# A change to a kernel

A Trainium2 kernel in raw Bass. Each change is traced through the code before it is run; then its result is given, and at the end why.

## The inputs

From the reference program:

~~~python
kernel_name = 'mk_perceiver_d1_seqx_r4_5c07e9'
~~~

The reference program's inputs, by name, type and shape:

~~~text
x: float32 [16, 64, 256]
ctx_1024: float32 [16, 256, 256]
L0_xattn_Wq: float32 [256, 256]
L0_xattn_Wk: float32 [256, 256]
L0_xattn_Wv: float32 [256, 256]
L0_attn_Wq: float32 [256, 256]
L0_attn_Wk: float32 [256, 256]
L0_attn_Wv: float32 [256, 256]
L0_attn_g_scale: float32 []
L0_ffn_gate_w: float32 [8, 256]
L0_ffn_lb_bias: float32 [8]
L0_ffn_expert_gate_w: float32 [8, 128, 256]
L0_ffn_expert_up_w: float32 [8, 128, 256]
L0_ffn_expert_down_w: float32 [8, 256, 128]
L0_ffn_shared_gate_w: float32 [256, 256]
L0_ffn_shared_up_w: float32 [256, 256]
L0_ffn_shared_down_w: float32 [256, 256]
~~~

## The kernel

This version passes the check below. Parts that the changes do not touch are left out, as marked.

~~~python
from contextlib import ExitStack
import concourse.bass as bass
from concourse import mybir
ALU = mybir.AluOpType
ACT = mybir.ActivationFunctionType
AX = mybir.AxisListType
F32 = mybir.dt.float32
F32R = mybir.dt.float32r
F16 = mybir.dt.float16
P = 128
D = 256
KC = D // P
BATCH = 16
SEQ = 64
CTX = 256
TOK = BATCH * SEQ
TILES = TOK // P
GB = P // SEQ
GK = GB * CTX
XH = 4
XD = D // XH
XP = XH // 2
SH = 16
SD = D // SH
SP_ = SH // 2
NE = 8
CH = 128
WARM_UP = 20
SHARED = 2
CHUNKS = SHARED + NE
WC = 2 * KC * CH + D
WEIGHT_PIECES = (slice(0, 2 * KC * CH), slice(2 * KC * CH, WC))
WBUF = 4
SELF_LO_ON_DVE = TILES - 2
EARLY = WBUF
HALF = TOK // 2
EPS_LN = 1e-5
EPS_NORM = 1e-12
XSCALE = float(XD) ** -0.5
LOG_LIFT = 2.0 ** 20
HALF_LOG = 6.931471805599453
LIFT = 8.317766166719343
PARTS = ((0, 0), (0, 1), (1, 0))
def step_of(c, half):
    return EARLY * half + c if c < EARLY else 2 * c + half
STEPS = [(c, half) for half in range(2) for c in range(EARLY)] + \
        [(c, half) for c in range(EARLY, CHUNKS) for half in range(2)]
def gate_up_banks(k):
    if k < EARLY:
        return (4, 5) if k % 2 == 0 else (2, 0)
    return (1, 3) if k % 2 == 0 else (0, 2)
def downs_through(c):
    return TILES * max(c, SHARED - 1)
def build(nc, x, ctx_t, w_cross, w_self, g_scale, gate_w, lb_bias, w_ffn, ident32, ident16, rank, out):
    with ExitStack() as ctx:
        def sb(name, shape, dt=F32):
            return ctx.enter_context(nc.sbuf_tensor(name, shape, dt))
        def sem(name):
            return ctx.enter_context(nc.semaphore(name))
# ... lines 60 to 71 left out
        xs = sb("xs", [P, TILES, D])
# ... lines 73 to 95 left out
        att = sb("att", [P, D])
# ... lines 97 to 107 left out
        kbd = sb("kbd", [P, SP_, GB, 2, SEQ], F16)
        vbd = [sb(f"vbd_{n}", [P, 3, GB, SP_, 2, SD + 1], F16) for n in ("hi", "lo")]
# ... lines 110 to 112 left out
        att2 = sb("att2", [P, D])
        et = sb("et", [NE, TOK])
        S = sb("S", [P, TILES, NE])
# ... lines 116 to 122 left out
        tally = sb("tally", [P, TILES, 2, NE])
# ... lines 124 to 126 left out
        wmean = sb("wmean", [P, NE])
        coef = sb("coef", [P, TILES, NE])
        wf_raw = [wx_raw[:, :, :, :].rearrange("p a c n -> p (a c n)")[:, n * WC:(n + 1) * WC] for n in range(2)]
        wf_own = [sb(f"wf_{n}", [P, 2, WC], F32R) for n in ("hi", "lo")]
        wf = [[wf_own[n][:, 0, :], wf_own[n][:, 1, :]]
              + [cx[n][:, u].rearrange("p c k -> p (c k)")[:, 0:WC] for u in range(2)] for n in range(2)]
        sg = p32[:, :, :, :].rearrange("p b m k -> p b (m k)")
        h32 = [sq[:, :], raw[:, :]]
        hh = [qbd[n][:, :, :, :].rearrange("p m b q -> p (m b q)").rearrange("p (u t) -> p u t", u=WBUF)
              for n in range(2)]
        ps = ctx.enter_context(nc.psum_tensor("ps", [P, 8, 512], F32))
        def bank(b):
            return ps[:, b, :]
        d_const, d_ident = sem("d_const"), sem("d_ident")
        d_x = [sem(f"d_x{n}") for n in range(2)]
        d_wx = [sem(f"d_wx{n}") for n in range(3)]
        d_ws = sem("d_ws")
        d_ctx = [sem(f"d_ctx{n}") for n in range(2)]
        d_wf = [sem(f"d_wf{n}") for n in range(2)]
        d_out = sem("d_out")
        zeroed, values_cleared = sem("zeroed"), sem("values_cleared")
        pool_veps = sem("pool_veps")
        rstd_ready = [sem(f"rstd{n}_ready") for n in range(3)]
        wx_hi, wx_lo = sem("wx_hi"), sem("wx_lo")
        ws_hi, ws_lo = sem("ws_hi"), sem("ws_lo")
        cx_hi, cx_lo = sem("cx_hi"), sem("cx_lo")
        wf_hi, wf_lo = sem("wf_hi"), sem("wf_lo")
# ... lines 154 to 164 left out
        gate_done, up_done, down_done = sem("gate_done"), sem("up_done"), sem("down_done")
# ... lines 166 to 168 left out
        k_hi, v_hi, pt_ready = sem("k_hi"), sem("v_hi"), sem("pt_ready")
# ... lines 170 to 181 left out
        k_lo, v_lo, sv_lo = sem("k_lo"), sem("v_lo"), sem("sv_lo")
        ss_sum, ss_ready = sem("ss_sum"), sem("ss_ready")
        rsum_ready, att_ready, x_cross = sem("rsum_ready"), sem("att_ready"), sem("x_cross")
        rsum2_ready, att2_ready, x_self = sem("rsum2_ready"), sem("att2_ready"), sem("x_self")
        qt_ready = sem("qt_ready")
        route = sem("route")
        tally_ready, coef_ready = sem("tally_ready"), sem("coef_ready")
        h_ready, h_lo, x_ffn = sem("h_ready"), sem("h_lo"), sem("x_ffn")
        SLOTS = TILES + 5
        def tile_of(slot, lag):
            g = slot - lag
            return g if 0 <= g < TILES else None
        block = ctx.enter_context(nc.Block())
        @block.sync
        def _(sp):
            def load_x(n):
                h = TILES // 2
                sp.dma_start(xs[:, n * h:(n + 1) * h, :],
                             x.rearrange("(t p) d -> p t d", p=P)[:, n * h:(n + 1) * h, :]).then_inc(d_x[n], 16)
            load_x(0)
            sp.dma_start(ctx_raw[0][:, :, :], ctx_t[0]).then_inc(d_ctx[0], 16)
            for n in (1, 0):
                sp.dma_start(wx_raw[:, n], w_cross[:, n]).then_inc(d_wx[n], 16)
            sp.dma_start(id32[:, :], ident32).then_inc(d_ident, 16)
            sp.dma_start(wx_raw[:, 2], w_cross[:, 2]).then_inc(d_wx[2], 16)
            load_x(1)
            for dst, src in ((id16[:, :], ident16), (rank_sb[:, :, :], rank),
                             (g_sb[:, :], g_scale), (bias_sb[:, :], lb_bias), (gate_raw[:, :, :], gate_w)):
                sp.dma_start(dst, src).then_inc(d_const, 16)
            def load_chunk(c):
                if c == 0:
                    sp.wait_ge(wx_lo, 3)
                if c >= 2:
                    sp.wait_ge(wf_lo, 2 * (c - 1))
                sp.dma_start(wf_raw[c % 2], w_ffn[c]).then_inc(d_wf[c % 2], 16)
            for g in range(1, TILES):
                if g == 2:
                    sp.dma_start(ws_raw[:, :, :], w_self).then_inc(d_ws, 16)
                if g in (4, 5):
                    load_chunk(g - 4)
                if g >= 2:
                    sp.wait_ge(cx_lo, g - 1)
                sp.dma_start(ctx_raw[g % 2][:, :, :], ctx_t[g]).then_inc(d_ctx[g % 2], 16)
            for c in range(2, CHUNKS):
                load_chunk(c)
            for n in range(TILES // 2):
                sp.wait_ge(x_ffn, downs_through(CHUNKS - 2) + 2 * n + 2)
                sp.dma_start(out.rearrange("(t p) d -> p t d", p=P)[:, 2 * n:2 * n + 2, :],
                             xs[:, 2 * n:2 * n + 2, :]).then_inc(d_out, 16)
            sp.wait_ge(d_out, 16 * (TILES // 2))
        @block.gpsimd
        def _(pool):
            def split_hi(dst, src):
                return pool.tensor_scalar(dst, src, 1.0, 0.0, ALU.mult, ALU.add)
            def inverse_std(n, g0, g1, stats_done):
                pool.wait_ge(ln_stats[n], stats_done)
                pool.tensor_scalar(veps[n][:, g0:g1], meanvar[n][:, g0:g1, 1], 1.0, EPS_LN, ALU.mult, ALU.add
                                   ).then_inc(pool_veps, 1)
                count["veps"] += 1
                pool.wait_ge(pool_veps, count["veps"])
                pool.tensor_tensor(rstd[n][:, g0:g1], veps[n][:, g0:g1], minus_half[:, 0:g1 - g0], ALU.pow
                                   ).then_inc(rstd_ready[n], g1 - g0)
            count = {"veps": 0}
            def context_hi(g):
                pool.wait_ge(d_ctx[g % 2], 16 * (g // 2 + 1))
                if g >= 2:
                    pool.wait_ge(v_done, (GK // P) * (g - 1))
                split_hi(cx[0][:, g % 2], ctx_raw[g % 2][:, :, :]).then_inc(cx_hi, 1)
            def context_lo(g):
                pool.wait_ge(cx_hi, g + 1)
                if g == 1:
                    pool.wait_ge(cx_lo, 1)
                pool.tensor_tensor(cx[1][:, g % 2], ctx_raw[g % 2][:, :, :], cx[0][:, g % 2].bitcast(F32),
                                   ALU.subtract).then_inc(cx_lo, 1)
            def chunk_hi(c, piece):
                if piece == 0:
                    pool.wait_ge(d_wf[c % 2], 16 * (c // 2 + 1))
                if c in (2, 3):
                    pool.wait_ge(v_done, (GK // P) * (TILES - 3 + c))
                if c >= WBUF:
                    pool.wait_ge(down_done, downs_through(c - WBUF)) if piece else \
                        pool.wait_ge(up_done, step_of(c - WBUF, 1) + 1)
                cols = WEIGHT_PIECES[piece]
                split_hi(wf[0][c % WBUF][:, cols], wf_raw[c % 2][:, cols]).then_inc(wf_hi, 1)
            def early_chunk(c):
                for piece, cols in enumerate(WEIGHT_PIECES):
                    chunk_hi(c, piece)
                    pool.wait_ge(wf_hi, 2 * c + piece + 1)
                    pool.tensor_tensor(wf[1][c % WBUF][:, cols], wf_raw[c % 2][:, cols],
                                       wf[0][c % WBUF][:, cols].bitcast(F32), ALU.subtract).then_inc(wf_lo, 1)
            def early_hidden_lo(k):
                c, half = STEPS[k]
                tokens = slice(half * HALF, (half + 1) * HALF)
                pool.wait_ge(s_done, GB * TILES)
                pool.wait_ge(h_hi, k + 1)
                pool.tensor_tensor(hh[1][:, c % WBUF, tokens], h32[k % 2],
                                   hh[0][:, c % WBUF, tokens].bitcast(F32), ALU.subtract).then_inc(h_lo, 1)
            def clear_queries(n, half):
                b = BATCH // 2
                pool.memset(qbd[n][:, :, half * b:(half + 1) * b, :].bitcast(F32), 0.0).then_inc(zeroed, 1)
            clear_queries(1, 0)
            context_hi(0)
            pool.wait_ge(const_ready, 1)
            inverse_std(0, 0, TILES // 2, TILES // 2)
            pool.memset(vx[1][:, :, :, :, XD:], 0.0).then_inc(zeroed, 1)
            pool.memset(vx[0][:, :, :, :, XD:], 1.0).then_inc(zeroed, 1)
            context_hi(1)
            context_lo(1)
            for n in range(2):
                clear_queries(n, 1)
            for n in range(2):
                pool.memset(gate_hl[n][:, :, :].bitcast(F32), 0.0).then_inc(zeroed, 1)
            inverse_std(0, TILES // 2, TILES, TILES)
            for i in range(SLOTS):
# ... lines 296 to 310 left out
                            pool.wait_ge(spv_done, g)
                        pool.tensor_tensor(sh[1][:, b], s32[:, b], sh[0][:, b], ALU.subtract).then_inc(s_lo, 1)
                if 2 <= i + 1 < TILES:
                    context_hi(i + 1)
                    context_lo(i + 1)
                if i == 1:
                    pool.memset(kbd[:, :, :, :, :].bitcast(F32), 0.0).then_inc(zeroed, 1)
                    for n in range(2):
                        pool.memset(vbd[n][:, :, :, :, :, :], 0.0).then_inc(values_cleared, 1)
                    pool.wait_ge(values_cleared, 2)
                    for j in range(2):
                        rows = slice(j * SEQ, (j + 1) * SEQ)
                        pool.memset(vbd[0][rows, :, :, :, j, SD:], 1.0).then_inc(values_cleared, 1)
                        pool.wait_ge(values_cleared, 3 + j)
                if TILES - 1 <= i < TILES + 2:
                    early_chunk(i - (TILES - 1))
                g = tile_of(i, 2)
                if g is not None:
                    pool.wait_ge(ss_ready, g + 1)
                    if g >= 2:
                        pool.wait_ge(unit_ready, g - 1)
                    pool.wait_ge(guess_ready, g + 1)
                    pool.tensor_tensor(newton[:, :], guess[:, :], guess[:, :], ALU.mult).then_inc(newton_step, 1)
                    pool.wait_ge(newton_step, 3 * g + 1)
                    pool.tensor_tensor(newton[:, :], newton[:, :], ssm[:, :], ALU.mult).then_inc(newton_step, 1)
                    pool.wait_ge(newton_step, 3 * g + 2)
                    pool.tensor_scalar(newton[:, :], newton[:, :], -0.5, 1.5, ALU.mult, ALU.add
# ... lines 338 to 350 left out
            for k in range(2, EARLY + 2):
                early_hidden_lo(k)
            chunk_hi(EARLY, 0)
            early_hidden_lo(EARLY + 2)
            chunk_hi(EARLY, 1)
            early_hidden_lo(EARLY + 3)
            for c in range(EARLY + 1, CHUNKS):
                for piece in range(2):
                    chunk_hi(c, piece)
        @block.scalar
        def _(act):
            def keys_hi(g, pairs=range(XP)):
                for m in pairs:
                    act.wait_ge(k_done, XP * g + m + 1)
                    act.copy(kt[0][:, m, :], bank(m)).then_inc(k_hi, 1)
            def values_hi(g):
                for n in range(2):
                    act.wait_ge(v_done, (GK // P) * g + 2 * n + 2)
                    act.copy(vx[0][:, g % 2, 2 * n:2 * n + 2, :, 0:XD],
                             bank(2 + n).rearrange("p (t h d) -> p t h d", t=2, h=XH)).then_inc(v_hi, 1)
            def gate_activation(k):
                act.wait_ge(gate_done, k + 1)
                if k == 0:
                    act.wait_ge(p_lo, GB * TILES)
                if k >= 2:
                    act.wait_ge(h_ready, k - 1)
                act.activation(sg[:, k % 2], bank(gate_up_banks(k)[0]), ACT.Silu).then_inc(sg_ready, 1)
            def hidden_hi(k):
                c, half = STEPS[k]
                act.wait_ge(h_ready, k + 1)
                if c >= WBUF:
                    act.wait_ge(down_done, downs_through(c - WBUF))
                act.copy(hh[0][:, c % WBUF, half * HALF:(half + 1) * HALF], h32[k % 2]).then_inc(h_hi, 1)
            def router_exp(n):
                act.wait_ge(logits_done, n + 1)
                act.activation(et[:, n * HALF:(n + 1) * HALF], bank(ROUTER_BANKS[n])[0:NE, :], ACT.Exp,
                               bias=bias_neg[:, 0:1], scale=-1.0).then_inc(et_ready, 1)
            def ln1_hi_part(n):
                act.wait_ge(ln1_turned, 2 * (n + 1))
                act.copy(lnt[0][:, :, n * 2 * P:(n + 1) * 2 * P].rearrange("p c (t m) -> p t c m", t=2),
                         bank(4 + n).rearrange("p (t c m) -> p t c m", t=2, c=KC)).then_inc(ln1_hi, 1)
            def queries_hi(half):
                if half == 0:
                    act.wait_ge(const_ready, 3)
                act.wait_ge(zeroed, 5 if half else 1)
                for m in range(XP):
                    act.wait_ge(q_done, 2 * half + m + 1)
                    src = bank(6 + m).rearrange("p (b q) -> p b q", q=SEQ)
                    for j in range(2):
                        rows = slice(j * XD, (j + 1) * XD)
                        act.activation(qbd[0][rows, m, half * 8:half * 8 + 8, j * SEQ:(j + 1) * SEQ], src[rows],
                                       ACT.Copy, scale=XSCALE).then_inc(q_hi, 1)
# ... lines 403 to 411 left out
            for i in range(SLOTS):
# ... lines 413 to 465 left out
                if g is not None:
# ... lines 467 to 471 left out
                    for j in range(2):
                        rows = slice(j * 4 * SD, (j + 1) * 4 * SD)
                        act.copy(kbd[rows, :, :, j, :], src[rows]).then_inc(kbd_ready, 1)
                g = tile_of(i, 2)
                if g is not None:
                    act.wait_ge(qkv_done, 2 * g + 1)
                    if g >= 1:
                        act.wait_ge(unit_ready, g)
                        act.wait_ge(ss_sum, g)
                    act.activation(sq[:, :], bank(0), ACT.Square).then_inc(sq_ready, 1)
                    act.copy(raw[:, :], bank(0)).then_inc(raw_ready, 1)
                    act.wait_ge(qkv_done, 2 * g + 2)
                    if g == 0:
                        act.wait_ge(values_cleared, 4)
                    for b in range(GB):
                        for j in range(2):
                            src = bank(6)[b * SEQ:(b + 1) * SEQ, 0:D].rearrange("p (a j d) -> p a j d", j=2, d=SD)
                            act.copy(vbd[0][j * SEQ:(j + 1) * SEQ, g % 3, b, :, j, 0:SD], src[:, :, j]
                                     ).then_inc(sv_hi, 1)
                    act.wait_ge(ss_ready, g + 1)
                    if g >= 1:
                        act.wait_ge(rnorm_ready, g)
                    act.activation(logs[:, :], ssm[:, :], ACT.Ln, scale=LOG_LIFT).then_inc(log_ready, 1)
                    act.wait_ge(log_ready, g + 1)
                    act.activation(guess[:, :], logs[:, :], ACT.Exp, scale=-0.5, bias=half_log[:, 0:1]
                                   ).then_inc(guess_ready, 1)
                if i == TILES + 3:
                    hidden_hi(2)
                    hidden_hi(3)
            router_exp(1)
            for c in range(CHUNKS):
                if c < EARLY:
                    gate_activation(step_of(c, 1))
                    hidden_hi(step_of(c, 1))
                else:
                    for half in range(2):
                        gate_activation(step_of(c, half))
                    for half in range(2):
                        hidden_hi(step_of(c, half))
        @block.vector
        def _(dve):
            count = {"route": 0}
            def normalize(n, g, dst, ready):
                dve.wait_ge(rstd_ready[n], g + 1)
                dve.wait_ge(ln_stats[n], g + 1)
                dve.tensor_scalar(dst, xs[:, g, :], meanvar[n][:, g, 0:1], rstd[n][:, g:g + 1],
                                  ALU.subtract, ALU.mult).then_inc(ready, 1)
            def weights_lo(k, n):
                dve.wait_ge(wx_hi, k + 1)
                dve.tensor_tensor(wx[1][:, n], wx_raw[:, n], wx[0][:, n].bitcast(F32), ALU.subtract
                                  ).then_inc(wx_lo, 1)
            def keys_lo(g, pairs=range(XP)):
                for m in pairs:
                    dve.wait_ge(k_hi, XP * g + m + 1)
                    dve.tensor_tensor(kt[1][:, m, :], bank(m), kt[0][:, m, :].bitcast(F32), ALU.subtract
                                      ).then_inc(k_lo, 1)
            def values_lo(g):
                for n in range(2):
                    dve.wait_ge(v_hi, 2 * g + n + 1)
                    view = (slice(None), g % 2, slice(2 * n, 2 * n + 2), slice(None), slice(0, XD))
                    dve.tensor_tensor(vx[1][view], bank(2 + n).rearrange("p (t h d) -> p t h d", t=2, h=XH),
                                      vx[0][view], ALU.subtract).then_inc(v_lo, 1)
            def context_lo(g):
                dve.wait_ge(cx_hi, g + 1)
                dve.tensor_tensor(cx[1][:, g % 2], ctx_raw[g % 2][:, :, :], cx[0][:, g % 2].bitcast(F32),
                                  ALU.subtract).then_inc(cx_lo, 1)
            def chunk_lo(c, piece):
                dve.wait_ge(wf_hi, 2 * c + piece + 1)
                dve.wait_ge(wf_lo, 2 * c + piece)
                dve.wait_ge(down_done, downs_through(c - WBUF)) if piece else \
                    dve.wait_ge(up_done, step_of(c - WBUF, 1) + 1)
                cols = WEIGHT_PIECES[piece]
                dve.tensor_tensor(wf[1][c % WBUF][:, cols], wf_raw[c % 2][:, cols],
                                  wf[0][c % WBUF][:, cols].bitcast(F32), ALU.subtract).then_inc(wf_lo, 1)
            def ln1_part(n):
                dve.wait_ge(ln1_hi, n + 1)
                cols = slice(n * 2 * P, (n + 1) * 2 * P)
                dve.tensor_tensor(lnt[1][:, :, cols].rearrange("p c (t m) -> p t c m", t=2),
                                  bank(4 + n).rearrange("p (t c m) -> p t c m", t=2, c=KC),
                                  lnt[0][:, :, cols].bitcast(F32).rearrange("p c (t m) -> p t c m", t=2),
                                  ALU.subtract).then_inc(ln1_lo, 1)
# ... lines 553 to 556 left out
            def stats_of_half(half):
                tiles = range(half * TILES // 2, (half + 1) * TILES // 2)
                dve.wait_ge(d_x[half], 16)
                for g in tiles:
                    dve.bn_stats(stats[0][:, g, :], xs[:, g, :]).then_inc(stat_ready[0], 1)
                dve.wait_ge(stat_ready[0], (half + 1) * TILES // 2)
                for g in tiles:
                    dve.bn_aggr(meanvar[0][:, g, :], stats[0][:, g, :]).then_inc(ln_stats[0], 1)
            def first_norm(g):
                if g >= 2:
                    dve.wait_ge(ln1_turned, g - 1)
                normalize(0, g, xn1[:, g % 2, :], xn1_ready)
            def queries_lo(half):
                for m in range(XP):
                    src = bank(6 + m).rearrange("p (b q) -> p b q", q=SEQ)
                    for j in range(2):
                        rows = slice(j * XD, (j + 1) * XD)
                        view = (rows, m, slice(half * 8, half * 8 + 8), slice(j * SEQ, (j + 1) * SEQ))
                        dve.wait_ge(q_hi, 4 * half + 2 * m + j + 1)
                        dve.scalar_tensor_tensor(out=qbd[1][view], in0=src[rows], scalar=XSCALE,
                                                 in1=qbd[0][view].bitcast(F32), op0=ALU.mult, op1=ALU.subtract
                                                 ).then_inc(q_lo, 1)
# ... lines 579 to 593 left out
            CROSS = (1, XH, XD, pv_done, rsum, rsum_ready, att, att_ready, x_cross)
            SELF = (2, SH, SD, spv_done, rsum2, rsum2_ready, att2, att2_ready, x_self)
            def row_sums(g, values, norm, heads, hd, done, rs, rs_ready, scaled, scaled_ready, x_done):
                dve.wait_ge(done, g + 1)
                dve.reciprocal(rs[:, g, :], values[:, :, hd]).then_inc(rs_ready, 1)
            def scale_values(g, values, norm, heads, hd, done, rs, rs_ready, scaled, scaled_ready, x_done):
                dve.wait_ge(rs_ready, g + 1)
                if g >= 1:
                    dve.wait_ge(x_done, g)
                dve.tensor_tensor(scaled[:, :].rearrange("p (h d) -> p h d", h=heads), values[:, :, 0:hd],
                                  rs[:, g, :].unsqueeze(2).to_broadcast([P, heads, hd]), ALU.mult
                                  ).then_inc(scaled_ready, 1)
            def add_values(g, values, norm, heads, hd, done, rs, rs_ready, scaled, scaled_ready, x_done):
                dve.wait_ge(scaled_ready, g + 1)
                dve.tensor_tensor(xs[:, g, :], xs[:, g, :], scaled[:, :], ALU.add).then_inc(x_done, 1)
            def first_stats(g, values, norm, heads, hd, done, rs, rs_ready, scaled, scaled_ready, x_done):
                dve.wait_ge(x_done, g + 1)
                dve.bn_stats(stats[norm][:, g, :], xs[:, g, :]).then_inc(stat_ready[norm], 1)
            def last_stats(g, values, norm, *rest):
                dve.wait_ge(stat_ready[norm], g + 1)
                dve.bn_aggr(meanvar[norm][:, g, :], stats[norm][:, g, :]).then_inc(ln_stats[norm], 1)
            def sum_of_squares(g):
                dve.wait_ge(sq_ready, g + 1)
                if g >= 1:
                    dve.wait_ge(ss_ready, g)
                dve.tensor_reduce(ss[:, :], sq[:, :].rearrange("p (h d) -> p h d", d=SD), AX.X, ALU.add
                                  ).then_inc(ss_sum, 1)
            def clamp_squares(g):
                dve.wait_ge(ss_sum, g + 1)
                if g >= 1:
                    dve.wait_ge(rnorm_ready, g)
                dve.tensor_scalar(ssm[:, :], ss[:, :], EPS_NORM ** 2, None, ALU.max).then_inc(ss_ready, 1)
            def self_value_lo(g, quarter):
                b, j = quarter // 2, quarter % 2
                if quarter == 0:
                    dve.wait_ge(sv_hi, 4 * (g + 1))
                src = bank(6)[b * SEQ:(b + 1) * SEQ, 0:D].rearrange("p (a j d) -> p a j d", j=2, d=SD)
                view = (slice(j * SEQ, (j + 1) * SEQ), g % 3, b, slice(None), j, slice(0, SD))
                dve.tensor_tensor(vbd[1][view], src[:, :, j], vbd[0][view], ALU.subtract).then_inc(sv_lo, 1)
            def negative_maxima(g, b):
                dve.wait_ge(s_done, GB * g + b + 1)
                dve.tensor_reduce(negmax[:, g, b, :], bank(4 + b).rearrange("p (m k) -> p m k", m=XP),
                                  AX.X, ALU.max, negate=True).then_inc(negmax_ready, 1)
            def self_probs_hi(g, b):
                dve.wait_ge(sexp_done, GB * g + b + 1)
                if g >= 1:
                    dve.wait_ge(spv_done, g)
                dve.tensor_copy(sh[0][:, b], s32[:, b]).then_inc(s_hi, 1)
            def self_probs_lo(g, b):
                dve.wait_ge(s_hi, GB * g + b + 1)
                dve.wait_ge(s_lo, GB * g + b)
                dve.tensor_tensor(sh[1][:, b], s32[:, b], sh[0][:, b], ALU.subtract).then_inc(s_lo, 1)
            def third_norm_lo(g):
                if g is not None:
                    cols = slice(g * P, (g + 1) * P)
                    dve.wait_ge(ln3_hi, g + 1)
                    dve.tensor_tensor(lnt[1][:, :, cols], bank(6)[:, 0:D].rearrange("p (c m) -> p c m", c=KC),
                                      lnt[0][:, :, cols].bitcast(F32), ALU.subtract).then_inc(ln3_lo, 1)
            def hidden(k):
                dve.wait_ge(sg_ready, k + 1)
                dve.wait_ge(up_done, k + 1)
                if k == 0:
                    dve.wait_ge(ss_sum, TILES)
                if k == 1:
                    dve.wait_ge(unit_ready, TILES)
                if k >= 2:
                    dve.wait_ge(h_hi, k - 1)
                    dve.wait_ge(h_lo, k - 1)
                dve.tensor_tensor(h32[k % 2], sg[:, k % 2], bank(gate_up_banks(k)[1]), ALU.mult
                                  ).then_inc(h_ready, 1)
            def hidden_lo(k):
                c, half = STEPS[k]
                tokens = slice(half * HALF, (half + 1) * HALF)
                dve.wait_ge(h_hi, k + 1)
                if k == 2 * EARLY:
                    dve.wait_ge(h_lo, k)
                dve.tensor_tensor(hh[1][:, c % WBUF, tokens], h32[k % 2],
                                  hh[0][:, c % WBUF, tokens].bitcast(F32), ALU.subtract).then_inc(h_lo, 1)
            def add_shared(half):
                for t in range(half * TILES // 2, (half + 1) * TILES // 2):
                    dve.wait_ge(down_done, 2 * (t // 2) + 2)
                    y = bank(4 + t % 4 // 2)[:, (t % 2) * D:(t % 2 + 1) * D]
                    dve.tensor_tensor(xs[:, t, :], y, xs[:, t, :], ALU.add).then_inc(x_ffn, 1)
            def add_expert(c):
                for t in range(TILES):
                    dve.wait_ge(down_done, downs_through(c - 1) + 2 * (t // 2) + 2)
                    dve.wait_ge(x_ffn, downs_through(c - 2) + t + 1 if c > SHARED else t + 1)
                    dve.scalar_tensor_tensor(out=xs[:, t, :], in0=bank(4 + t // 2)[:, (t % 2) * D:(t % 2 + 1) * D],
                                             scalar=coef[:, t, c - SHARED:c - SHARED + 1], in1=xs[:, t, :],
                                             op0=ALU.mult, op1=ALU.add).then_inc(x_ffn, 1)
            for i in range(SLOTS):
                rows, mine, cross, scores = tile_of(i, 3), tile_of(i, 5), tile_of(i, 2), tile_of(i, 1)
                def of_rows(step, *args):
                    if rows is not None:
                        step(rows, *args)
                def of_self(step):
                    if mine is not None:
                        step(mine, bank(3)[:, 0:SH * (SD + 1)].rearrange("p (h d) -> p h d", h=SH), *SELF)
                def of_cross(step):
                    if cross is not None:
                        step(cross, bank(2)[:, 0:XH * (XD + 1)].rearrange("p (h d) -> p h d", h=XH), *CROSS)
                def of_scores(b):
                    if scores is not None:
                        negative_maxima(scores, b)
# ... lines 698 to 733 left out
                if rows is not None:
                    dve.wait_ge(rnorm_ready, rows + 1)
                    dve.wait_ge(raw_ready, rows + 1)
                    if rows >= 1:
                        dve.wait_ge(stack_ready, 2 * rows)
                    dve.tensor_tensor(unit[:, :, :, :].rearrange("p a h d -> p (a h) d"),
                                      raw[:, :].rearrange("p (h d) -> p h d", d=SD),
# ... lines 741 to 761 left out
                    if g >= 1:
                        dve.wait_ge(ln3_turned, g)
                    normalize(2, g, xn3[:, :], xn3_ready)
                if i == 1:
                    first_norm(6)
                    first_norm(7)
                if 1 <= i < TILES:
                    keys_lo(i)
                if i == 1:
                    ln1_part(2)
                    ln1_part(3)
                g = tile_of(i, 3)
                if g is not None:
                    twice = [unit[:, a].unsqueeze(2).to_broadcast([P, SH, 2, SD]) for a in range(2)]
                    views = [stack[a][:, :, :, :].rearrange("p h (u w) d -> p h u w d", u=2) for a in range(2)]
                    his = [views[0][:, :, :, 0, :], views[1][:, :, 0, :, :]]
                    los = [views[0][:, :, :, 1, :], views[1][:, :, 1, :, :]]
                    dve.wait_ge(unit_ready, g + 1)
# ... lines 780 to 826 left out
            def step(ins):
                ins.then_inc(route, 1)
                count["route"] += 1
                dve.wait_ge(route, count["route"])
            def over_experts(a):
                return a[:, :].unsqueeze(2).to_broadcast([P, TILES, NE])
            def over_tiles(a):
                return a[:, :].unsqueeze(1).to_broadcast([P, TILES, NE])
            def pick_first(src, best, hot):
                step(dve.tensor_reduce(best[:, :], src[:, :, :], AX.X, ALU.max))
                step(dve.tensor_tensor(r1[:, :, :], src[:, :, :], over_experts(best), ALU.is_equal))
                step(dve.tensor_tensor(r1[:, :, :], r1[:, :, :], rank_sb[:, :, :], ALU.mult))
                step(dve.tensor_reduce(pick[:, :], r1[:, :, :], AX.X, ALU.max))
                step(dve.tensor_tensor(hot[:, :, :], r1[:, :, :], over_experts(pick), ALU.is_equal))
# ... lines 841 to 858 left out
            step(dve.tensor_tensor(r1[:, :, :], S[:, :, :], tally[:, :, 1, :], ALU.mult))
            dve.tensor_tensor(tally[:, :, 0, :], r1[:, :, :], over_experts(rden), ALU.mult).then_inc(tally_ready, 1)
            add_shared(1)
            chunk_lo(4, 1)
            dve.wait_ge(tally_done, 1)
            step(dve.tensor_reduce(total[:, :], bank(7)[:, 0:TILES * 2 * NE].rearrange("p (t e) -> p e t", t=TILES),
                                   AX.X, ALU.add))
            step(dve.tensor_scalar(cnt[:, :], total[:, NE:], 1.0, None, ALU.max))
            step(dve.reciprocal(rcnt[:, :], cnt[:, :]))
            step(dve.tensor_tensor(wmean[:, :], total[:, 0:NE], rcnt[:, :], ALU.mult))
            step(dve.tensor_tensor(coef[:, :, :], tally[:, :, 1, :], over_tiles(wmean), ALU.mult))
            for c in range(SHARED, CHUNKS):
                if c + 3 < CHUNKS:
                    for piece in range(2):
                        chunk_lo(c + 3, piece)
                if c + 2 < CHUNKS:
                    for half in range(2):
                        hidden(step_of(c + 2, half))
                    for half in range(2):
                        hidden_lo(step_of(c + 2, half))
                add_expert(c)
        @block.tensor
        def _(pe):
            def product(dst, lhs, rhs, k):
                n = 0
                for c in range(k):
                    for a, b in PARTS:
                        mm = pe.matmul(dst, lhs(a, c), rhs(b, c), start=(n == 0), stop=(n == 3 * k - 1))
                        n += 1
                return mm
            def key_pair(m, g):
                product(bank(m), lambda a, c: wx[a][:, 1, c, m * P:(m + 1) * P],
                        lambda b, c: cx[b][:, g % 2, c, :], KC).then_inc(k_done, 1)
            def keys(g):
                pe.wait_ge(cx_lo, g + 1)
                for m in range(XP):
                    key_pair(m, g)
            def values(t, g):
                product(bank(2 + t // 2)[:, (t % 2) * D:(t % 2 + 1) * D],
                        lambda a, c: cx[a][:, g % 2, c, t * P:(t + 1) * P],
                        lambda b, c: wx[b][:, 2, c, :], KC).then_inc(v_done, 1)
            def gate_or_up(k, u):
# ... lines 901 to 905 left out
                if k == 1:
                    pe.wait_ge(att_ready, TILES) if u == 0 else pe.wait_ge(raw_ready, TILES)
                if k == EARLY:
                    pe.wait_ge(et_ready, 1) if u == 0 else pe.wait_ge(att2_ready, TILES)
                elif k == EARLY + 1:
                    pe.wait_ge(h_ready, EARLY)
                elif k >= 2:
                    pe.wait_ge(sg_ready, k - 1) if u == 0 else pe.wait_ge(h_ready, k - 1)
                product(bank(gate_up_banks(k)[u]),
                        lambda a, kc: wf[a][c % WBUF][:, (u * KC + kc) * CH:(u * KC + kc + 1) * CH],
                        lambda b, kc: lnt[b][:, kc, half * HALF:(half + 1) * HALF], KC
                        ).then_inc((gate_done, up_done)[u], 1)
            def gate_and_up(k):
                gate_or_up(k, 0)
                gate_or_up(k, 1)
            def logits(n):
                product(bank(ROUTER_BANKS[n]), lambda a, c: gate_hl[a][:, c, :],
                        lambda b, c: lnt[b][:, c, n * HALF:(n + 1) * HALF], KC).then_inc(logits_done, 1)
            def down_shared(half, tiles=range(TILES // 2)):
                pe.wait_ge(wf_lo, 2 * SHARED)
                pe.wait_ge(h_lo, step_of(SHARED - 1, half) + 1)
                if half == 0:
                    pe.wait_ge(h_ready, 3)
                else:
                    pe.wait_ge(x_ffn, TILES // 2)
                for t in (half * TILES // 2 + n for n in tiles):
                    product(bank(4 + t % 4 // 2)[:, (t % 2) * D:(t % 2 + 1) * D],
                            lambda a, c: hh[a][:, c, t * P:(t + 1) * P],
                            lambda b, c: wf[b][c][:, 2 * KC * CH:], SHARED).then_inc(down_done, 1)
            def down(c):
                pe.wait_ge(wf_lo, 2 * c + 2)
                pe.wait_ge(h_lo, step_of(c, 1) + 1)
                for t in range(TILES):
                    pe.wait_ge(x_ffn, downs_through(c - 2) + 2 * (t // 2) + 2 if c > SHARED else TILES)
                    product(bank(4 + t // 2)[:, (t % 2) * D:(t % 2 + 1) * D],
                            lambda a, k: hh[a][:, c % WBUF, t * P:(t + 1) * P],
                            lambda b, k: wf[b][c % WBUF][:, 2 * KC * CH:], 1).then_inc(down_done, 1)
            def turn_first_norm(g):
                pe.wait_ge(xn1_ready, g + 1)
                for c in range(KC):
                    o = ((g % 2) * KC + c) * P
                    mm = pe.transpose(bank(4 + g // 2)[:, o:o + P], xn1[:, g % 2, c * P:(c + 1) * P], id32[:, :])
                mm.then_inc(ln1_turned, 1)
            def queries(half):
                pe.wait_ge(ln1_lo, 2 * (half + 1))
                for m in range(XP):
                    product(bank(6 + m),
                            lambda a, c: wx[a][:, 0, c, m * P:(m + 1) * P],
                            lambda b, c: lnt[b][:, c, half * HALF:(half + 1) * HALF], KC).then_inc(q_done, 1)
# ... lines 955 to 967 left out
            def all_values(i, blocks):
# ... lines 969 to 971 left out
                if g == 0:
                    pe.wait_ge(wx_lo, 3)
                    pe.wait_ge(zeroed, 3)
                else:
                    pe.wait_ge(v_lo, 2 * g)
# ... lines 977 to 1129 left out
                             ).then_inc(e_turned, 1)
            gate_and_up(6)
            down_shared(1)
            gate_and_up(7)
            for c in range(SHARED, CHUNKS):
                if c + 2 < CHUNKS:
                    for half in range(2):
                        gate_and_up(step_of(c + 2, half))
                        if c == SHARED and half == 0:
                            pe.wait_ge(tally_ready, 1)
                            pe.matmul(bank(7)[:, 0:TILES * 2 * NE], ones[:, :], tally[:, :, :, :],
                                      start=True, stop=True).then_inc(tally_done, 1)
                if c == SHARED:
                    pe.wait_ge(route, ROUTE_TOTALS)
                down(c)
ROUTER_BANKS = (1, 6)
ROUTE_TOTALS = 2 + 5 + 1 + 5 + 5 + 1
def kernel(x, ctx_1024, L0_xattn_Wq, L0_xattn_Wk, L0_xattn_Wv, L0_attn_Wq, L0_attn_Wk, L0_attn_Wv,
           L0_attn_g_scale, L0_ffn_gate_w, L0_ffn_lb_bias, L0_ffn_expert_gate_w, L0_ffn_expert_up_w,
           L0_ffn_expert_down_w, L0_ffn_shared_gate_w, L0_ffn_shared_up_w, L0_ffn_shared_down_w):
    import numpy as np
    import concourse.bacc as bacc
    from concourse.bass_utils import run_bass_kernel_spmd
    def chunks(w):
        w = np.asarray(w)
        return w.T.reshape(w.shape[1] // P, P, w.shape[0]).transpose(1, 0, 2)
    def chunk_weights(gate, up, down):
        return np.concatenate([chunks(gate).reshape(P, -1), chunks(up).reshape(P, -1), np.asarray(down).T], axis=1)
    ctx_t = np.asarray(ctx_1024).reshape(TILES, GB, CTX, KC, P).transpose(0, 4, 3, 1, 2).reshape(TILES, P, KC, GK)
    sg, su, sd = (np.asarray(a) for a in (L0_ffn_shared_gate_w, L0_ffn_shared_up_w, L0_ffn_shared_down_w))
    eg, eu, ed = (np.asarray(a) for a in (L0_ffn_expert_gate_w, L0_ffn_expert_up_w, L0_ffn_expert_down_w))
    w_ffn = [chunk_weights(sg[n * CH:(n + 1) * CH], su[n * CH:(n + 1) * CH], sd[:, n * CH:(n + 1) * CH])
             for n in range(SHARED)]
    w_ffn += [chunk_weights(eg[n], eu[n], ed[n]) for n in range(NE)]
    arrays = {
        "x_tokens": np.asarray(x).reshape(TOK, D),
        "ctx_t": ctx_t,
        "w_cross": np.stack([chunks(w) for w in (L0_xattn_Wq, L0_xattn_Wk, L0_xattn_Wv)], axis=1),
        "w_self": np.concatenate([chunks(w) for w in (L0_attn_Wq, L0_attn_Wk, L0_attn_Wv)], axis=2),
        "g_scale": np.broadcast_to(np.asarray(L0_attn_g_scale).reshape(1, 1), (P, 1)),
        "gate_w": chunks(L0_ffn_gate_w),
        "lb_bias": np.asarray(L0_ffn_lb_bias).reshape(NE, 1),
        "w_ffn": np.stack(w_ffn),
        "ident32": np.eye(P, dtype=np.float32),
        "ident16": np.eye(P, dtype=np.float16),
        "rank": np.broadcast_to(np.arange(NE, 0, -1, dtype=np.float32), (P, TILES, NE)),
    }
    arrays = {k: np.ascontiguousarray(v) for k, v in arrays.items()}
    nc = bacc.Bacc("TRN2", target_bir_lowering=False, num_devices=1)
    args = [nc.dram_tensor(k, v.shape, mybir.dt.from_np(v.dtype), kind="ExternalInput").ap()
            for k, v in arrays.items()]
    out = nc.dram_tensor("out", (TOK, D), F32, kind="ExternalOutput").ap()
    build(nc, *args, out)
    r = run_bass_kernel_spmd(nc, [arrays], core_ids=[0])
    return r.results[0]["out"].reshape(BATCH, SEQ, D)
~~~

## The check

Each version is built for the chip and then run in the instruction-level simulator with its race detector on. The run must end, and the outputs must be finite and agree with the reference within bounds. A version can fail by a data race, a semaphore race, a deadlock, NaN or inf, wrong values, a read of memory that it has not written, or a refusal by the build. The simulator fills memory that was never written with NaN and refuses most reads of bytes that still belong to an earlier tile.

## Change 1, to the kernel above

~~~diff
--- before.py
+++ after.py
@@ -34,6 +34,8 @@
 SELF_LO_ON_DVE = TILES - 2
 EARLY = WBUF
 HALF = TOK // 2
+ON_DVE = TILES - GB
+ON_POOL = TILES - ON_DVE
 EPS_LN = 1e-5
 EPS_NORM = 1e-12
 XSCALE = float(XD) ** -0.5
@@ -49,6 +51,8 @@
     if k < EARLY:
         return (4, 5) if k % 2 == 0 else (2, 0)
     return (1, 3) if k % 2 == 0 else (0, 2)
+def dve_adds_before(c):
+    return TILES + ON_DVE * (c - SHARED)
 def downs_through(c):
     return TILES * max(c, SHARED - 1)
 def build(nc, x, ctx_t, w_cross, w_self, g_scale, gate_w, lb_bias, w_ffn, ident32, ident16, rank, out):
@@ -131,6 +135,7 @@
         wf = [[wf_own[n][:, 0, :], wf_own[n][:, 1, :]]
               + [cx[n][:, u].rearrange("p c k -> p (c k)")[:, 0:WC] for u in range(2)] for n in range(2)]
         sg = p32[:, :, :, :].rearrange("p b m k -> p b (m k)")
+        y_late = [att, att2]
         h32 = [sq[:, :], raw[:, :]]
         hh = [qbd[n][:, :, :, :].rearrange("p m b q -> p (m b q)").rearrange("p (u t) -> p u t", u=WBUF)
               for n in range(2)]
@@ -144,7 +149,7 @@
         d_ctx = [sem(f"d_ctx{n}") for n in range(2)]
         d_wf = [sem(f"d_wf{n}") for n in range(2)]
         d_out = sem("d_out")
-        zeroed, values_cleared = sem("zeroed"), sem("values_cleared")
+        zeroed, pairs_cleared = sem("zeroed"), sem("pairs_cleared")
         pool_veps = sem("pool_veps")
         rstd_ready = [sem(f"rstd{n}_ready") for n in range(3)]
         wx_hi, wx_lo = sem("wx_hi"), sem("wx_lo")
@@ -187,6 +192,7 @@
         route = sem("route")
         tally_ready, coef_ready = sem("tally_ready"), sem("coef_ready")
         h_ready, h_lo, x_ffn = sem("h_ready"), sem("h_lo"), sem("x_ffn")
+        y_scaled, x_pool = sem("y_scaled"), sem("x_pool")
         SLOTS = TILES + 5
         def tile_of(slot, lag):
             g = slot - lag
@@ -225,7 +231,10 @@
             for c in range(2, CHUNKS):
                 load_chunk(c)
             for n in range(TILES // 2):
-                sp.wait_ge(x_ffn, downs_through(CHUNKS - 2) + 2 * n + 2)
+                if 2 * n < ON_DVE:
+                    sp.wait_ge(x_ffn, dve_adds_before(CHUNKS - 1) + 2 * n + 2)
+                else:
+                    sp.wait_ge(x_pool, ON_POOL * NE)
                 sp.dma_start(out.rearrange("(t p) d -> p t d", p=P)[:, 2 * n:2 * n + 2, :],
                              xs[:, 2 * n:2 * n + 2, :]).then_inc(d_out, 16)
             sp.wait_ge(d_out, 16 * (TILES // 2))
@@ -314,14 +323,14 @@
                     context_hi(i + 1)
                     context_lo(i + 1)
                 if i == 1:
-                    pool.memset(kbd[:, :, :, :, :].bitcast(F32), 0.0).then_inc(zeroed, 1)
+                    pool.memset(kbd[:, :, :, :, :].bitcast(F32), 0.0).then_inc(pairs_cleared, 1)
                     for n in range(2):
-                        pool.memset(vbd[n][:, :, :, :, :, :], 0.0).then_inc(values_cleared, 1)
-                    pool.wait_ge(values_cleared, 2)
+                        pool.memset(vbd[n][:, :, :, :, :, :], 0.0).then_inc(pairs_cleared, 1)
+                    pool.wait_ge(pairs_cleared, 3)
                     for j in range(2):
                         rows = slice(j * SEQ, (j + 1) * SEQ)
-                        pool.memset(vbd[0][rows, :, :, :, j, SD:], 1.0).then_inc(values_cleared, 1)
-                        pool.wait_ge(values_cleared, 3 + j)
+                        pool.memset(vbd[0][rows, :, :, :, j, SD:], 1.0).then_inc(pairs_cleared, 1)
+                        pool.wait_ge(pairs_cleared, 4 + j)
                 if TILES - 1 <= i < TILES + 2:
                     early_chunk(i - (TILES - 1))
                 g = tile_of(i, 2)
@@ -354,9 +363,18 @@
             early_hidden_lo(EARLY + 2)
             chunk_hi(EARLY, 1)
             early_hidden_lo(EARLY + 3)
-            for c in range(EARLY + 1, CHUNKS):
-                for piece in range(2):
-                    chunk_hi(c, piece)
+            for c in range(SHARED, CHUNKS):
+                if c + 3 < CHUNKS:
+                    for piece in range(2):
+                        chunk_hi(c + 3, piece)
+                for t in range(ON_DVE, TILES):
+                    n = ON_POOL * (c - SHARED) + t - ON_DVE
+                    pool.wait_ge(y_scaled, n + 1)
+                    if c == SHARED:
+                        pool.wait_ge(x_ffn, TILES)
+                    else:
+                        pool.wait_ge(x_pool, n - ON_POOL + 1)
+                    pool.tensor_tensor(xs[:, t, :], xs[:, t, :], y_late[t - ON_DVE][:, :], ALU.add).then_inc(x_pool, 1)
         @block.scalar
         def _(act):
             def keys_hi(g, pairs=range(XP)):
@@ -482,7 +500,7 @@
                     act.copy(raw[:, :], bank(0)).then_inc(raw_ready, 1)
                     act.wait_ge(qkv_done, 2 * g + 2)
                     if g == 0:
-                        act.wait_ge(values_cleared, 4)
+                        act.wait_ge(pairs_cleared, 5)
                     for b in range(GB):
                         for j in range(2):
                             src = bank(6)[b * SEQ:(b + 1) * SEQ, 0:D].rearrange("p (a j d) -> p a j d", j=2, d=SD)
@@ -498,6 +516,15 @@
                 if i == TILES + 3:
                     hidden_hi(2)
                     hidden_hi(3)
+            def scale_expert(c):
+                if c == SHARED:
+                    act.wait_ge(coef_ready, 1)
+                if c > SHARED:
+                    act.wait_ge(x_pool, ON_POOL * (c - SHARED))
+                act.wait_ge(down_done, downs_through(c))
+                for t in range(ON_DVE, TILES):
+                    act.activation(y_late[t - ON_DVE][:, :], bank(4 + t // 2)[:, (t % 2) * D:(t % 2 + 1) * D], ACT.Copy,
+                                   scale=coef[:, t, c - SHARED:c - SHARED + 1]).then_inc(y_scaled, 1)
             router_exp(1)
             for c in range(CHUNKS):
                 if c < EARLY:
@@ -508,6 +535,9 @@
                         gate_activation(step_of(c, half))
                     for half in range(2):
                         hidden_hi(step_of(c, half))
+                    scale_expert(c - 2)
+            for c in (CHUNKS - 2, CHUNKS - 1):
+                scale_expert(c)
         @block.vector
         def _(dve):
             count = {"route": 0}
@@ -675,9 +705,9 @@
                     y = bank(4 + t % 4 // 2)[:, (t % 2) * D:(t % 2 + 1) * D]
                     dve.tensor_tensor(xs[:, t, :], y, xs[:, t, :], ALU.add).then_inc(x_ffn, 1)
             def add_expert(c):
-                for t in range(TILES):
+                for t in range(ON_DVE):
                     dve.wait_ge(down_done, downs_through(c - 1) + 2 * (t // 2) + 2)
-                    dve.wait_ge(x_ffn, downs_through(c - 2) + t + 1 if c > SHARED else t + 1)
+                    dve.wait_ge(x_ffn, dve_adds_before(c) - ON_DVE + t + 1 if c > SHARED else t + 1)
                     dve.scalar_tensor_tensor(out=xs[:, t, :], in0=bank(4 + t // 2)[:, (t % 2) * D:(t % 2 + 1) * D],
                                              scalar=coef[:, t, c - SHARED:c - SHARED + 1], in1=xs[:, t, :],
                                              op0=ALU.mult, op1=ALU.add).then_inc(x_ffn, 1)
@@ -765,11 +795,13 @@
                 if i == 1:
                     first_norm(6)
                     first_norm(7)
-                if 1 <= i < TILES:
-                    keys_lo(i)
                 if i == 1:
                     ln1_part(2)
+                    keys_lo(i, range(1))
                     ln1_part(3)
+                    keys_lo(i, range(1, XP))
+                elif i < TILES:
+                    keys_lo(i)
                 g = tile_of(i, 3)
                 if g is not None:
                     twice = [unit[:, a].unsqueeze(2).to_broadcast([P, SH, 2, SD]) for a in range(2)]
@@ -866,17 +898,26 @@
             step(dve.tensor_scalar(cnt[:, :], total[:, NE:], 1.0, None, ALU.max))
             step(dve.reciprocal(rcnt[:, :], cnt[:, :]))
             step(dve.tensor_tensor(wmean[:, :], total[:, 0:NE], rcnt[:, :], ALU.mult))
-            step(dve.tensor_tensor(coef[:, :, :], tally[:, :, 1, :], over_tiles(wmean), ALU.mult))
+            dve.tensor_tensor(coef[:, :, :], tally[:, :, 1, :], over_tiles(wmean), ALU.mult).then_inc(coef_ready, 1)
+            dve.wait_ge(coef_ready, 1)
             for c in range(SHARED, CHUNKS):
                 if c + 3 < CHUNKS:
                     for piece in range(2):
                         chunk_lo(c + 3, piece)
-                if c + 2 < CHUNKS:
+                if c + 2 < CHUNKS - 1:
                     for half in range(2):
                         hidden(step_of(c + 2, half))
                     for half in range(2):
                         hidden_lo(step_of(c + 2, half))
-                add_expert(c)
+                    add_expert(c)
+                elif c + 2 < CHUNKS:
+                    hidden(step_of(c + 2, 0))
+                    hidden_lo(step_of(c + 2, 0))
+                    add_expert(c)
+                    hidden(step_of(c + 2, 1))
+                    hidden_lo(step_of(c + 2, 1))
+                else:
+                    add_expert(c)
         @block.tensor
         def _(pe):
             def product(dst, lhs, rhs, k):
@@ -936,7 +977,12 @@
                 pe.wait_ge(wf_lo, 2 * c + 2)
                 pe.wait_ge(h_lo, step_of(c, 1) + 1)
                 for t in range(TILES):
-                    pe.wait_ge(x_ffn, downs_through(c - 2) + 2 * (t // 2) + 2 if c > SHARED else TILES)
+                    if c == SHARED:
+                        pe.wait_ge(x_ffn, TILES)
+                    elif t < ON_DVE:
+                        pe.wait_ge(x_ffn, dve_adds_before(c - 1) + 2 * (t // 2) + 2)
+                    else:
+                        pe.wait_ge(y_scaled, ON_POOL * (c - SHARED))
                     product(bank(4 + t // 2)[:, (t % 2) * D:(t % 2 + 1) * D],
                             lambda a, k: hh[a][:, c % WBUF, t * P:(t + 1) * P],
                             lambda b, k: wf[b][c % WBUF][:, 2 * KC * CH:], 1).then_inc(down_done, 1)
@@ -1133,7 +1179,7 @@
             gate_and_up(7)
             for c in range(SHARED, CHUNKS):
                 if c + 2 < CHUNKS:
-                    for half in range(2):
+                    for half in range(2 if c + 2 < CHUNKS - 1 else 1):
                         gate_and_up(step_of(c + 2, half))
                         if c == SHARED and half == 0:
                             pe.wait_ge(tally_ready, 1)
@@ -1142,6 +1188,8 @@
                 if c == SHARED:
                     pe.wait_ge(route, ROUTE_TOTALS)
                 down(c)
+                if c + 2 == CHUNKS - 1:
+                    gate_and_up(step_of(c + 2, 1))
 ROUTER_BANKS = (1, 6)
 ROUTE_TOTALS = 2 + 5 + 1 + 5 + 5 + 1
 def kernel(x, ctx_1024, L0_xattn_Wq, L0_xattn_Wk, L0_xattn_Wv, L0_attn_Wq, L0_attn_Wk, L0_attn_Wv,
~~~

### Trace

1. Hunks in order.
 - Constants: `ON_DVE` = 8 - 2 = 6, `ON_POOL` = 2; `dve_adds_before(c)` = 8 + 6(c - 2).
 - `y_late = [att, att2]` names two existing [128, 256] F32 buffers.
 - `values_cleared` becomes `pairs_cleared`, and the `kbd` memset moves to it from `zeroed`.
 - New semaphores `y_scaled`, `x_pool`.
 - Stores: pairs 0 to 2 wait on `x_ffn`, pair 3 on `x_pool`.
 - Pool: the tail loop interleaves `chunk_hi(c + 3)` with adds into `xs` tiles 6 and 7.
 - Scalar: `pairs_cleared` 5; `scale_expert` reads bank 7 and writes `y_late`.
 - Vector: `add_expert` covers t = 0 to 5; `keys_lo` and `ln1_part` are reordered at i = 1, with a new `elif`; `coef` increments `coef_ready`; the last chunk's halves are split around `add_expert(7)`.
 - Tensor: `down` waits on `y_scaled` for t = 6 and 7; the gate and up of step 19 move behind `down(7)`.

2. Clears. Pool increments `pairs_cleared` for `kbd`, `vbd[0]`, `vbd[1]`, then waits 3: every clear has completed. The ones give 4 and 5, each waited for. Scalar waits 5 before writing `vbd`. Printed `zeroed` increments now stop at 7 (1 query clear, 2 for `vx`, 2 query clears, 2 for `gate_hl`). Printed waits ask for 1, 3 and 5. The lines just before the `kbd` copy are left out, so a wait there for 8 can be neither shown nor excluded.

3. `y_late`. Is `att` or `att2` still in use when Scalar writes? `add_values` reads each and raises `x_cross` or `x_self`; `first_stats` on Vector waits for that. `coef_ready` comes far behind on Vector, and `scale_expert(2)` waits for it. For c = 3, `x_pool` 2 means both Pool reads of expert 2 have ended; for c = 9 the wait is 14. No overwrite is open here. Operands are legal: Scalar reads PSUM and takes a [128, 1] scale, while Pool sees only SBUF, as the Trainium skill's PSUM page demands.

4. Bank 7. `scale_expert(2)` waits `down_done` 16: 8 shared products plus 8 of expert 2. `down(3)` at t = 6 waits `y_scaled` 2, so both reads have ended before its first write to the bank. At c = 9 it waits 14, seven experts times two. The tally reduction also reads bank 7: `ROUTE_TOTALS` = 19, while the removed `coef` step lay behind the reduction, `cnt`, `rcnt` and `wmean`. The steps in the middle are partly left out, but the removed increment was the last printed one, after the reduction.

5. Adds. Vector at c = 3, t = 0 waits `x_ffn` 14 - 6 + 1 = 9, exactly expert 2's first add. At c = 9, t = 5: 50 - 6 + 6 = 50. `down(3)` at t = 0 waits 8 + 2 = 10, both readers of bank 4. Stores wait 52, 54 and 56; the total is 8 + 48 = 56. Pool n = 0 waits `y_scaled` 1 and `x_ffn` 8; n = 2 waits `x_pool` 1, the earlier add to tile 6; the final total is 16. The `xs` order closes.

6. Deadlock in the tail? Pool reaches `chunk_hi(6)` only after expert 2's adds. These need `scale_expert(2)`, which needs `down(2)` and Scalar's steps 8 and 9; none needs chunk 6. For c = 7, Scalar runs `gate_activation(18)`, then `gate_activation(19)`, before `hidden_hi(18)`. Vector waits for that in `hidden_lo(18)`, ahead of `add_expert(7)`. Step 19's gate follows `down(7)`, whose waits are `wf_lo` 16, `y_scaled` 10, `x_ffn` up to expert 6's adds and `h_lo` 16, all supplied earlier. No cycle. `hidden(19)` asks `h_hi` 18 and `h_lo` 18, both passed. `down(8)` asks `h_lo` 18 and `down(9)` 20, matching the increments.

7. The Vector reorder. The old guard was `if 1 <= i < TILES: keys_lo(i)`. The new one is `if i == 1: ... elif i < TILES: keys_lo(i)`, inside `for i in range(SLOTS)`, which begins at 0. What happens at i = 0? `i == 1` is false and 0 < 8 is true, so `keys_lo(0)` is issued here, where the passing code issued nothing. At i = 1 pairs 0 and 1 are each done once; at i = 2 to 7 as before.

8. Could this be the first and only `keys_lo(0)`? Tile 0's `kt[1]` must exist for `PARTS` entries using part 1, and the passing code's printed loop starts at tile 1. So tile 0's remainders are made by lines left out, and no hunk removes that work. The added call is thus a second pass. Its waits, `k_hi` 1 and 2, are thresholds already met by the first pass's needs, so nothing stops it or ties it to the present contents of banks 0 and 1.

9. Consequences. The extra call reads `bank(m)` and `kt[0][:, m, :]` and rewrites `kt[1][:, m, :]`, raising `k_lo` by 2 more. Once the first pass has reported, the next users of these places are released: Tensor's `key_pair(m, 1)` writes bank m, and Tensor reads `kt[1]` for tile 0's scores. None of them has a printed wait for the second pass. The PSUM page of the Trainium skill states that Tensor writing and Vector reading one bank and quadrant together is a collision; the rewrite of `kt[1]` under a Tensor read is likewise unordered.

10. The count also slips. Each tile should add XP = 2 to `k_lo`, so tile 1 ends at 4. The duplicate brings it to 4 with tile 0 alone, so a count-based consumer of tile 1 can go on before `keys_lo(1)` has written `kt[1]`, and every later tile is released one tile early. The exact Tensor waits are left out, but an extra 2 can only loosen them. It blocks nobody, so this fault points to unordered access rather than a hang.

11. Weighing. The expert split over Scalar and Pool closes by counts, and the last-chunk split has no cycle. The possible missing `zeroed` increment rests on an unseen line. The dropped lower bound is on printed lines, and acts at slot 0, before anything in the tail. The forecast is a data race on the key banks or on `kt`; wrong scores would follow if the detector stayed silent.

Verdict before the run: it fails with a data race (chance of passing: 12 in 100).

### Result

The version failed with a data race.

~~~text
PsumBankConflict: PSUM bank conflict (core 0): DVE READ(ps) and the earlier PE WRITE(ps) both use PSUM bank 0, partitions 0-31, and nothing orders them: the earlier instruction is PE instruction #89 and engine DVE is only synchronized with PE instructions through #52.
Prior Instruction I-2344 :  PE Matmult wait:S[cx_lo]>=2 out=[dt.float32@ps_set:[[4096, 128], [1, 512]]] in=[dt.float32r@cx_hi_set+1024:[[2048, 128], [1, 512]], dt.float32r@wx_hi_set+512:[[1536, 128], [1, 128]]] start_tensor_calc=True stop_tensor_calc=False tile_size=(128, 128) tile_position=(0, 0) 
Current Instruction I-1165 : DVE TensorTensor wait:S[k_hi]>=1 out=[dt.float32r@kt_lo_set:[[1024, 128], [1, 512]]] in=[dt.float32@ps_set:[[4096, 128], [1, 512]], dt.float32@kt_hi_set:[[1024, 128], [1, 512]]] op=AluOpType.subtract  update:S[k_lo]++1
~~~

## Trying a fix

Steps 7 to 9 found it: I-1165 is the added `keys_lo(0)`, its `k_hi` wait of 1 long met, reading bank 0; I-2344, under `cx_lo` 2, is `keys(1)` writing it. Restoring the lost lower bound at `elif i < TILES:` removes read, rewrite and surplus `k_lo` counts.

~~~diff
--- before.py
+++ after.py
@@ -801,5 +801,5 @@
                     ln1_part(3)
                     keys_lo(i, range(1, XP))
-                elif i < TILES:
+                elif 1 < i < TILES:
                     keys_lo(i)
                 g = tile_of(i, 3)
~~~

Slot 0 issues no second pass, slot 1 still does each pair once, and slots 2 to 7 do both, so `k_lo` again grows by two per tile. No new instruction or count is brought in. The remaining risk lies in what this early race hid: a left-out `zeroed` wait, the new order around `ln1_part`, or the tail split. The printed counts there close, so a pass is likely. Chance of passing: 86 in 100.

The patched version passed the check.

The pass confirms the added bound: the extra pass is gone, so the order fault is cured without a new wait, and `keys_lo` and `ln1_part` keep their new order at slot 1. Nothing is given up. That the reported read was the added call, not tile 0's first pass, rests on left-out lines, though the pass supports it. No other place shows the slip; the patched version was not run on a chip.

## Why change 1 failed

The deciding rule is in the Trainium skill's PSUM page: a Tensor write and a Vector read of one bank and quadrant must be kept apart. Before the change, the bound in `if 1 <= i < TILES:` kept slot 0 from issuing the call. On a chip an overlap raises `PSUM_COLLISION` and colliding reads mostly get wrong data, so an overlap there would do harm; the failing version was not run on a chip.

The trace in hindsight. The forecast of a data race was right. Step 7 decided it by running the new guard at i = 0, and step 9 named the pair that the message reports.

Steps 8, 9 and 10 rested on left-out lines for tile 0's first pass and for the Tensor waits, and step 4 on partly unseen routing steps. The `zeroed` doubt of step 2 is settled for the simulator, since the patched version passes with those lines unchanged. The surplus `k_lo` count of step 10 is absent there.

To carry over. When a guarded call is split into a special case and an `elif`, run the new condition at every loop value, the first included. A lost lower bound can issue an extra call whose semaphore thresholds are already met, and these do not order it with later writes to what it reads.
